# ConvNeXt block with response normalization and a low-rank channel gate

A Trainium2 kernel in Tile, and a series of changes to it. Each change is traced through the code, then its result is given.

The first phase runs 48 rounds of eight channels: TensorE computes the 7x7 depthwise convolution from `tmat` and `xts` in four row tiles, each into its own PSUM bank of `pcs`, while the spare columns of those banks (`ends`) take small products of the weights. `settle` adds the bias on ScalarE (in the last round, half of it on VectorE), transposes on VectorE into `yt`, sums `pcs` into `acc`, and adds the squares into `ssum` on GpSimd; `yt` is then stored to `yd` in DRAM. Beside the convolution, the rounds scale and center the first weight matrix in `ws` and write signed sums of weight blocks to `u1d` and `u2d`. Each image is then read back from `yd` (the last 16 channels of image 0 are copied from `yt` directly) and passes through the two block-combined matrix products, the activation, the response normalization and the gate. `keep` fixes the program order of the instructions it wraps, and the framework adds the semaphores for data dependencies and the slots of each tile pool.

## The inputs

The reference program's inputs, by name, type and shape:

~~~text
x: float32 [32, 384, 28, 28]
L0_conv_dw_w: float32 [384, 1, 7, 7]
L0_conv_dw_b: float32 [384]
L0_conv_ln_g: float32 [384]
L0_conv_ln_b: float32 [384]
L0_conv_w1: float32 [384, 1536]
L0_conv_b1: float32 [1536]
L0_conv_grn_g: float32 [1536]
L0_conv_grn_b: float32 [1536]
L0_conv_w2: float32 [1536, 384]
L0_conv_b2: float32 [384]
L1_conv_W1: float32 [8, 384]
L1_conv_W2_1: float32 [8, 48]
L1_conv_W2_2: float32 [8]
L1_conv_W3: float32 [8, 384]
L1_conv_Wfc: float32 [384, 24]
~~~

## The kernel

This version passes the check below. Parts that the changes do not touch are left out, as marked.

~~~python
from contextlib import ExitStack
from itertools import product
import concourse.bass as bass
import concourse.tile as tile
from concourse import mybir
from concourse.masks import make_identity
from concourse._compat import with_exitstack
F32 = mybir.dt.float32
AF = mybir.ActivationFunctionType
ALU = mybir.AluOpType
AX = mybir.AxisListType
P = 128
C = 384
CB = C // P
FF = 4 * C
FB = FF // P
HW = 28
NT = HW * HW
NH = NT // 2
RH = HW // 2
R = 8
EPS = 1e-6
NQD = 4
RQ = HW // NQD
PW = 32
YR = RQ * HW
YP = RQ * PW
S0 = HW - 4
FL = 8 * PW
TC = 2 * NQD
NK = C // TC
NWARM = 54
ROWS_IN = (0, 1, 2, 3, -1, 4, -2, 5, -3, 6)
FORMS = (
# ... lines 35 to 45 left out
UPSTEPS = (
# ... lines 47 to 62 left out
FIRST_UP = (
# ... lines 64 to 79 left out
NS = len(UPSTEPS)
PLACE = {step[0]: i for i, step in enumerate(UPSTEPS)}
KT = FB // 3
SUMS = (
# ... lines 84 to 123 left out
STEPS = (
# ... lines 125 to 163 left out
UPPARTS = (("A", 0, "+20-21"), ("B", 3, "+10-11"), ("C", 3, "+00+9B"))
PARTS = (
# ... lines 166 to 176 left out
SCALED = (1, 3, 2, 0)
ND = len(STEPS)
KD = FB // 4
NQ4 = NT // 4
SLOTS = 15
UD = 2
TURNED = 10
UG = 5
def terms(text):
    return [
        (1 if text[i] == "+" else -1, int(text[i + 1]), text[i + 2])
        for i in range(0, len(text), 3)
    ]
@with_exitstack
def convnext_gate_kernel(
# ... lines 192 to 196 left out
    w1: bass.AP,
    fvec: bass.AP,
    w2: bass.AP,
    aw: bass.AP,
    w22: bass.AP,
    wfcT: bass.AP,
    out: bass.AP,
):
    nc = tc.nc
    B = x.shape[0]
    const = ctx.enter_context(tc.tile_pool(name="const", bufs=1))
    dram = ctx.enter_context(tc.tile_pool(name="dram", bufs=1, space=bass.MemoryType.DRAM))
    smp = ctx.enter_context(tc.tile_pool(name="smp", bufs=3))
    fs = [dram.tile([P + 1, FL], F32, name=f"fs_{cb}") for cb in range(CB)]
    yd = dram.tile([P, C, YP], F32, name="yd")
    rsd = dram.tile([P, YR], F32, name="rsd")
    u1d = dram.tile([KT, P, NS, P], F32, name="u1d")
    u2d = dram.tile([ND // UD, P, UD * KD * P], F32, name="u2d")
    ident = const.tile([P, P], F32, name="ident")
    make_identity(nc, ident)
    NV = 5 * CB + 3 * FB
    vecs = const.tile([P, NV], F32, name="vecs")
    dwb_t, lng_t, lnb_t, b2_t, w21_t = (vecs[:, i * CB : (i + 1) * CB] for i in range(5))
    b1_t, gg_t, gb_t = (vecs[:, 5 * CB + i * FB : 5 * CB + (i + 1) * FB] for i in range(3))
    b1f = const.tile([P, FB], F32, name="b1f")
    ones_f = const.tile([P, P], F32, name="ones_f")
    nc.gpsimd.memset(ones_f, 1.0)
    NQ = 3 * CB
    gate = const.tile([P, NQ, R], F32, name="gate")
    fct = const.tile([P, CB, NQ, R], F32, name="fct")
    stats = const.tile([P, NQD * YR + 2 * YP], F32, name="stats")
    ssum = stats[:, : NQD * YR]
    acc = stats[:, NQD * YR :]
    dws = const.tile([P, 1], F32, name="dws")
    nc.gpsimd.memset(stats, 0.0)
    eps_t = const.tile([P, 1], F32, name="eps_t")
    nc.gpsimd.memset(eps_t, EPS)
    yip = ctx.enter_context(tc.tile_pool(name="yip", bufs=1))
    yis = {}
    ws = const.tile([P, CB * FF], F32, name="ws")
    NU1 = 6
    u1_tiles = []
    def load_u1(t, i, pin=False):
        n = len(u1_tiles) % NU1
        w = ws[:, n * UG * P : (n + 1) * UG * P].rearrange("p (g c) -> p g c", c=P)
        ins = nc.sync.dma_start(w, u1d[t, :, i : i + UG, :])
        if pin:
            tc.keep_in_program_order(ins)
        u1_tiles.append(w)
        return w
    first_u1 = {}
    NA = len(FORMS) - 1
    room = const.tile([P, CB * NT + NA * NH], F32, name="room")
    room_acc = room[:, : CB * NT].rearrange("p (k n) -> p k n", k=CB)
    room_af = room[:, CB * NT :].rearrange("p (i n) -> p i n", n=NH)
    x_tiles, accs, feats, rbs = {}, {}, {}, {}
    ssqs, gscs, gates, ys, ops = {}, {}, {}, {}, {}
    last_u2 = []
    EARLY_G = (0, 1)
    def load_y(b):
        yi = yis[b] = yip.tile([P, CB, NQD, YP], F32, tag="yi", name=f"yi_{b}")
        with tc.issue_after(last_u2[-1]) if last_u2 else ExitStack():
            for cb in range(CB):
                ins = load_y_part(b, yi, cb, 0, P)
                if b == 1:
                    tc.keep_in_program_order(ins)
        if b > 1:
            load_rb(b)
    def load_rb(b):
        if b == 0:
            rb = d_room[:, : NQD * YR].rearrange("p (q n) -> p q n", n=YR)
        else:
            rb = rbp.tile([P, NQD, YR], F32, tag="rb", name=f"rb_{b}")
        rbs[b] = rb
        ins = nc.sync.dma_start(
            rb,
            bass.AP(
                tensor=rsd.tensor,
                offset=rsd.offset + b * YR,
                ap=[[0, P], [B * YR, NQD], [1, YR]],
            ),
        )
        if b <= 1:
            tc.keep_in_program_order(ins)
    def load_y_part(b, yi, cb, p0, p1):
        return nc.sync.dma_start(
            yi[p0:p1, cb],
            yd.rearrange("(q b) c n -> b c q n", b=B)[b, cb * P + p0 : cb * P + p1],
        )
    def rows(v):
        return v.rearrange("p q (k w) -> p (q k) w", w=PW)[:, :, :HW]
    def flat(v):
        return v.rearrange("p q n -> p (q n)")
    def normed(b, cbs=range(CB)):
        if b not in accs:
            accs[b] = (
                xp.tile([P, CB, NT], F32, tag="x", name=f"acc_{b}") if b == 1 else room_acc
# ... lines 294 to 303 left out
    def affine(eng, out, in_, mul, add):
        if eng is nc.vector:
            eng.tensor_scalar(out, in_, mul, add, ALU.mult, ALU.add)
        else:
            eng.activation(out, in_, AF.Identity, bias=add, scale=mul)
    def forms_up(b, names=None, eng=nc.gpsimd):
        if b not in feats:
            acc = accs.pop(b)
            o = feats[b] = {
                f"{k}{'ab'[h]}": acc[:, k, h * NH : (h + 1) * NH]
# ... lines 314 to 317 left out
            if b == 1:
                n = -(-ns * NH // (KD * NQ4))
                reserved.extend(slots[SLOTS - n :])
                del slots[SLOTS - n :]
                aft = d_room[:, (SLOTS - n) * KD * NQ4 :]
                af = [aft[:, n * NH : (n + 1) * NH] for n in range(ns)]
            else:
# ... lines 325 to 328 left out
        for name, place, in0, in1, op in FORMS:
            if names and name not in names:
                continue
            if name != "w":
# ... lines 333 to 337 left out
    with ExitStack() as one:
        tp = one.enter_context(tc.tile_pool(name="tp", bufs=1))
        ufp = one.enter_context(tc.tile_pool(name="ufp", bufs=6))
        ycp = one.enter_context(tc.tile_pool(name="ycp", bufs=3))
        yep = one.enter_context(tc.tile_pool(name="yep", bufs=2))
        sqp = one.enter_context(tc.tile_pool(name="sqp", bufs=2))
        pscs = [
            one.enter_context(tc.tile_pool(name=f"psc{i}", bufs=4, space=bass.MemoryType.PSUM))
# ... lines 346 to 348 left out
        def bank1(name, other=0):
            return pscs[(n_now + other) % 2].tile([P, 512], F32, tag="pc", name=name)
        scr = yip.tile([P, CB, NQD, YP], F32, tag="yi", name="scr")
        scr = scr.rearrange("p k q n -> p (k q n)")
        nscr = 0
        def scratch(shape, parts=P):
            nonlocal nscr
            n = 1
            for d in shape:
                n *= d
            t = scr[:parts, nscr : nscr + n]
            nscr += n
            if len(shape) == 1:
                return t
            names = "abc"[: len(shape)]
            return t.rearrange(
                f"p ({' '.join(names)}) -> p {' '.join(names)}", **dict(zip(names, shape))
            )
        keep = tc.keep_in_program_order
        NXI, NXT, NT2 = 3, 6, 3
        NN = RQ * B
        XR, TR = 2, 4
        XW = XR * 2 * NT + PW - HW
        xis = [
            room[:, CB * NT : CB * NT + XW] if n == 0 else tp.tile([P, XW], F32, name=f"xi_{n}")
            for n in range(NXI)
        ]
        xts = [tp.tile([P, HW, PW], F32, name=f"xt_{n}") for n in range(NXT)]
        tmat = [tp.tile([P, PW + TR * 2 * FL], F32, name=f"tmat_{n}") for n in range(NT2)]
        lr = tp.tile([P, CB, 2], F32, name="lr")
        mcol = tp.tile([P, FB], F32, name="mcol")
        dwb = tp.tile([P, C], F32, name="dwb")
        dww = scratch([CB, 49])
        tab = scratch([CB, FL])
        awt = scratch([2, CB, R])
        w22b = scratch([R])
        wfc = scratch([C])
        grp = scratch([CB, R])
        grp_a = scratch([CB, R])
        vrows = scratch([P])
        zrow = scratch([FL], 1)
        def load_x(m, rounds=None):
            r0, r1 = rounds or (0, XR)
            for q in (0, 2, 1, 3) if m < NXI else range(NQD):
                eng = nc.scalar if m < NXI and q >= 2 else nc.sync
                base = x[:1, TC * (XR * m + r0) + 2 * q, :]
                keep(
                    eng.dma_start(
                        xis[m % NXI][
                            PW * q : PW * (q + 1),
                            PW - HW + r0 * 2 * NT : PW - HW + r1 * 2 * NT,
                        ],
                        bass.AP(
                            tensor=base.tensor,
                            offset=base.offset,
                            ap=[[C * NT, B], [TC * NT, r1 - r0], [1, 2 * NT]],
                        ),
                    )
                )
        def load_t(m, rounds=None, qs=(0, 2, 1, 3)):
            r0, r1 = rounds or (0, TR)
            cb, r = divmod((m * TR + r0) * TC, P)
            for q in qs:
                keep(
                    nc.sync.dma_start(
# ... lines 414 to 416 left out
                        bass.AP(
                            tensor=fs[cb].tensor,
                            offset=fs[cb].offset + (r + 2 * q) * FL,
                            ap=[[1, PW], [TC * FL, r1 - r0], [1, 2 * FL]],
                        ),
                    )
                )
        nc.scalar.dma_start(dww, dw_w.rearrange("(cb p) t -> p cb t", p=P))
        load_x(0, (0, 1))
        nc.vector.memset(tab, 0.0)
        nc.vector.memset(zrow, 0.0)
        for t in (wfc, vrows):
            nc.gpsimd.memset(t, 0.0)
        for t in xis:
            nc.gpsimd.memset(t[:, : PW - HW], 0.0)
        for t in tmat:
            nc.gpsimd.memset(t[:, :PW], 0.0)
        def sequences(cb):
            keep(
                nc.vector.tensor_copy(
                    tab[:, cb, S0 : S0 + 7 * PW].rearrange("p (y x) -> p y x", x=PW)[:, :, :7],
                    dww[:, cb, :].rearrange("p (y x) -> p y x", x=7)[:, ::-1, ::-1],
                )
            )
            keep(
                nc.scalar.dma_start(fs[cb][:P, :], tab[:, cb, :])
            )
            keep(nc.scalar.dma_start(fs[cb][P:, :], zrow))
        def turn_x(n):
            src = xis[n // XR % NXI]
            for g in range(2):
                v = src[:, (n % XR * 2 + g) * NT + PW - 1 :]
                keep(
                    nc.vector.transpose(
                        xts[(2 * n + g) % NXT],
                        bass.AP(
                            tensor=v.tensor,
                            offset=v.offset,
                            ap=[v.ap[0], [HW, HW], [-1, PW]],
                        ),
                    )
                )
        sequences(0)
        load_t(0, (0, 1))
        load_x(0, (1, 2))
        nc.scalar.dma_start(dwb, cvec[0:1, :].broadcast_to([P, C]))
        for g in range(2):
            warmth = bank1(f"warmth_{g}")
            for i in range(NWARM // 2):
                keep(nc.tensor.matmul(warmth[:, :P], ones_f, ones_f, start=True, stop=True))
        turn_x(0)
        load_t(0, (1, TR))
        for i in range(XR):
            load_x(1, (i, i + 1))
        turn_x(1)
        w1r = ws.rearrange("p (k f) -> p k f", f=FF)
        w1v = ws.rearrange("p (k t m c) -> p t k m c", t=KT, m=3, c=P)
        w2v = ws.rearrange("p (t k m c) -> p t k m c", t=KD, k=4, c=P)
        U1, U2, U2E = 13, 26, NK - 3
        stores = []
        SG = 24
        def kept(op):
            return lambda *args, **kw: keep(op(*args, **kw))
        def gate_weights(ends):
            kept(nc.vector.tensor_scalar)(gate[:, :CB, :], awt[:, 0], 1.0 / NT, None, ALU.mult)
            kept(nc.vector.tensor_copy)(gate[:, 2 * CB :, :], awt[:, 1])
            for cb in range(CB):
                kept(nc.vector.tensor_scalar)(
                    grp[:, cb, :], w22b, w21_t[:, cb : cb + 1], None, ALU.mult
                )
            G = C // R
            kept(nc.gpsimd.affine_select)(
                out=grp_a, in_=grp, pattern=[[P, CB], [-G, R]], compare_op=ALU.is_ge,
                fill=0.0, base=0, channel_multiplier=1,
            )
            kept(nc.gpsimd.affine_select)(
                out=gate[:, CB : 2 * CB, :], in_=grp_a, pattern=[[-P, CB], [G, R]],
                compare_op=ALU.is_ge, fill=0.0, base=G - 1, channel_multiplier=-1,
            )
            for cb in range(CB):
                kept(nc.vector.tensor_copy)(
                    fct[:, cb].rearrange("p (v q) r -> p v q r", v=3),
                    ends[cb][:, : 3 * R]
                    .rearrange("p (v r) -> p v r", v=3)
                    .unsqueeze(2)
                    .to_broadcast([P, 3, CB, R]),
                )
        pair = {}
        shared = {}
        held = tp.tile([P, 4, KD * P], F32, name="held")
        homes = {
            **{("u1", k): room[:, (i + 1) * KT * P : (i + 2) * KT * P] for i, k in enumerate("ABC")},
            **{("u2", k): room[:, i * KD * P : (i + 1) * KD * P] for i, k in enumerate("CGBDEJ")},
            **{("u2", k): held[:, i] for i, k in enumerate("AHFI")},
        }
        def blocks(which, wv, text):
            todo = sorted(terms(text), key=lambda x: (-x[0], x[1] == 9))
            return [
                (sg, shared[which, k] if m == 9 else wv[:, :, int(k), m, :]) for sg, m, k in todo
            ]
        def summed(t, blks):
            if len(blks) > 1 and blks[0][0] > 0:
                (_, a), (sg, c) = blks[:2]
                keep(nc.gpsimd.tensor_tensor(t, a, c, ALU.add if sg > 0 else ALU.subtract))
                blks = blks[2:]
            else:
                keep(nc.scalar.activation(t, blks[0][1], AF.Identity, scale=float(blks[0][0])))
                blks = blks[1:]
            for sg, blk in blks:
                keep(nc.gpsimd.tensor_tensor(t, t, blk, ALU.add if sg > 0 else ALU.subtract))
        def part_w(which, wv, name, text):
            t = homes[which, name].rearrange("p (t c) -> p t c", c=P)
            summed(t, blocks(which, wv, text))
            shared[which, name] = t
        def form_w(name, wv, text, to, dst=()):
            if not dst or dst[0] == 0:
                pair["t"] = ufp.tile([P, UD * KD, P], F32, tag="uf", name=name)
            n = wv.shape[1]
            at = dst[0] * n if dst else 0
            t = pair["t"][:, at : at + n, :]
            summed(t, blocks(name[:2], wv, text))
            if not dst:
                stores.append((n_now + 2, to, t))
            elif dst[0] == UD - 1:
                stores.append((n_now + (3 if n_now < NK - 6 else 2), to, pair["t"]))
        def end_product(dst, w, v):
            keep(
                nc.tensor.matmul(dst, w, v, start=False, stop=True, skip_group_check=True)
            )
        def center_sums(pb):
            for n in range(FB):
                for cb in range(CB):
                    end_product(
                        pb[:, 2 * n : 2 * n + 2], w1r[:, cb, n * P : (n + 1) * P], lr[:, cb]
                    )
        means = room[:, : 4 * P]
        def center_means(g):
            pm = bank1(f"pm_{g}", 1)
            for i in range(4):
                f = 4 * g + i
                keep(
                    nc.tensor.matmul(
                        pm[:, i * P : (i + 1) * P], mcol[:, f : f + 1].to_broadcast([P, P]),
                        ident, start=True, stop=True,
                    )
                )
            keep(nc.scalar.activation(means, pm, AF.Identity))
        def center_w(g):
            for cb in range(CB):
                w = w1r[:, cb, 4 * g * P : 4 * (g + 1) * P]
                keep(
                    nc.vector.scalar_tensor_tensor(
                        w, w, lng_t[:, cb : cb + 1], means, ALU.mult, ALU.add
                    )
                )
        def raw1(cb):
            load(
                ws.rearrange("p (cb f) -> p cb f", f=FF)[:, cb],
                w1[cb * P : (cb + 1) * P, :],
            )
        def raw2(i):
            load(
                ws.rearrange("p (fb c) -> p fb c", c=C)[:, 4 * i : 4 * i + 4],
                w2[4 * i * P : (4 * i + 4) * P, :].rearrange("(fb p) c -> p fb c", p=P),
            )
        def load(dst, src):
            keep(nc.sync.dma_start(dst, src))
        def vectors():
            load(vrows[: 5 * CB], cvec.rearrange("v (cb p) -> (v cb) p", p=P))
            load(vrows[5 * CB : NV], fvec.rearrange("v (fb p) -> (v fb) p", p=P))
        def gate_rows():
            for v in range(2):
                load(awt[:, v], aw[v].rearrange("(cb p) r -> p cb r", p=P))
        loads = {n: [] for n in range(NK)}
        for n, f, *args in (
            (0, load_x, 2, (0, 1)), (0, load_x, 2, (1, 2)),
            (1, load_t, 1), (3, vectors),
            (2, load_x, 3, (0, 1)), (2, load_x, 3, (1, 2)),
            (3, load_x, 4, (0, 1)), (3, load_x, 4, (1, 2)),
            (13, gate_rows), (14, load, wfc[: 3 * R], wfcT), (15, load, w22b, w22.broadcast_to([P, R])),
            (4, load_t, 2), *((5 + i, raw1, i) for i in range(CB)),
            *((k - 5, load_x, k // XR, (k % XR, k % XR + 1)) for k in range(5 * XR, NK)),
            *(
                (TR * m - 6 + q, load_t, m, None, (q,))
                for m in range(3, NK // TR)
                for q in range(NQD)
            ),
            *((U2 - 3 + i, raw2, i) for i in range(3)),
        ):
            loads[n].append((f, args))
        def conv(n, pcs):
            t = tmat[n // TR % NT2]
            first, last = ROWS_IN[0], ROWS_IN[-1]
            for rows_in in (ROWS_IN[:NQD + 2], ROWS_IN[NQD + 2 : NQD + 4], ROWS_IN[NQD + 4 :]):
                for i, g, q in product(rows_in, range(2), range(NQD)):
                    xt = xts[(2 * n + g) % NXT]
                    j0, j1 = (0, NQD) if -2 < i < NQD + 1 else (0, i + 4) if i < 0 else (i - 3, NQD)
                    k0, k1 = max(0, -i + NQD - 1) // NQD, min(RQ, RQ - i // NQD)
                    m0 = PW + (n % TR * 2 + g) * FL + PW * (3 - i + j0)
                    keep(
                        nc.tensor.matmul(
                            pcs[q][PW * j0 : PW * j1, g * NN + k0 * PW : g * NN + k1 * PW],
                            t[PW * q : PW * q + HW, m0 : m0 + PW * (j1 - j0)],
                            xt[PW * q : PW * q + HW, i + NQD * k0 : i + NQD * (k1 - 1) + 1 : NQD, :],
                            start=(i == first and g == 0), stop=(i == last and g == 1),
                            skip_group_check=True,
                        )
                    )
        def settle(n, pcs, yt):
            ye = yep.tile([P, NQD, 2, NN], F32, tag="ye", name=f"ye_{n}")
            last = n == NK - 1
            for q in range(NQD):
                for g in range(2):
                    c = TC * n + 2 * q + g
                    dst, src = ye[:, q, g, :], pcs[q][:, g * NN : (g + 1) * NN]
                    if last and q >= 2:
                        keep(nc.vector.tensor_scalar(dst, src, dwb[:, c : c + 1], None, ALU.add))
                    else:
                        keep(
                            nc.scalar.activation(
                                dst, src, AF.Identity, bias=dwb[:, c : c + 1], scale=1.0
                            )
                        )
            def sums():
                for q in range(NQD):
                    keep(nc.vector.tensor_tensor(acc, acc, pcs[q][:, : 2 * NN], ALU.add))
            if not last:
                sums()
            for h in range(2):
                keep(
                    nc.vector.transpose(
                        yt[:, 2 * h : 2 * h + 2].rearrange("p q g (k w) -> p (q g k) w", w=PW),
                        ye[:, 2 * h : 2 * h + 2].rearrange("p q g (k b) -> p (q g k) b", b=PW),
                    )
                )
            yv = yt.rearrange("p q g (k w) -> p (q g k) w", w=PW)[:, :, :HW]
            if last:
                sums()
            if n >= NK - 2:
                direct(n, yt)
            sq = sqp.tile([P, TC * YR], F32, tag="sq", name=f"sq_{n}")
            keep(nc.scalar.activation(sq.rearrange("p (k w) -> p k w", w=HW), yv, AF.Square))
            for h in range(2):
                keep(
                    nc.gpsimd.tensor_tensor(
                        ssum, ssum, sq[:, h * NQD * YR : (h + 1) * NQD * YR], ALU.add
                    )
                )
        def direct(n, yt):
            c0 = (TC * n) % P
            for h in range(NQD):
                keep(
                    (nc.scalar if n == NK - 1 else nc.sync).dma_start(
                        yis[0][c0 : c0 + TC, CB - 1, h, :],
                        yt[h * B : h * B + 1].rearrange("p q g n -> p (q g) n"),
                    )
                )
        def first_image(cb):
            keep(
                nc.scalar.activation(
                    room_acc[:, cb].rearrange("p (k w) -> p k w", w=HW), rows(yis[0][:, cb]),
                    AF.Identity,
                )
            )
        accs[0] = room_acc
        for n in range(NK):
# ... lines 683 to 685 left out
            if n == NK - 2:
                warm = smp.tile([P, 1], F32, tag="warm", name="warm", bufs=1)
                nc.scalar.activation(warm, eps_t, AF.Sqrt)
            if n == NK - 1:
                for i in (UG, 2 * UG, 0):
                    for t in range(2):
                        first_u1[t, i // UG] = load_u1(t, i)
            pcs = [bank1(f"pc_{n}_{q}") for q in range(NQD)]
            conv(n, pcs)
            ends = [p[:, 2 * NN :] for p in pcs]
            if n == 6:
                end_product(ends[0][:, :NV], vrows, ident[:, :NV])
            if n == 9:
                center_sums(ends[0])
            if n == SG:
                for cb in range(CB):
                    end_product(
                        ends[cb][:, : 3 * R], wfc[:, cb * P : (cb + 1) * P],
                        ident[:, : 3 * R],
                    )
            if 10 <= n < 10 + CB:
                center_means(n - 10)
            yt = ycp.tile([P, NQD, 2, YP], F32, tag="yc", name=f"yt_{n}")
            if n + 2 < NK:
                turn_x(n + 2)
            settle(n, pcs, yt)
            if n == 6:
                keep(nc.vector.tensor_copy(vecs, ends[0][:, :NV]))
                keep(nc.vector.tensor_copy(lr[:, :, 0], lnb_t))
                keep(nc.vector.tensor_scalar(lr[:, :, 1], lng_t, -1.0 / C, None, ALU.mult))
            if n == 9:
                pbv = ends[0][:, : 2 * FB].rearrange("p (f v) -> p f v", v=2)
                keep(nc.vector.tensor_tensor(b1f, pbv[:, :, 0], b1_t, ALU.add))
                keep(nc.vector.tensor_copy(mcol, pbv[:, :, 1]))
            if 10 <= n < 10 + CB:
                center_w(n - 10)
            for h in range(2):
                c0 = TC * n + NQD * h
                keep(
                    nc.scalar.dma_start(
                        yd[:, c0 : c0 + NQD, :],
                        yt[:, 2 * h : 2 * h + 2].rearrange("p q g n -> p (q g) n"),
                    )
                )
            while stores and stores[0][0] <= n:
                _, dst, u = stores.pop(0)
                keep(nc.sync.dma_start(dst, u))
            if 2 <= n < CB + 1:
                sequences(n - 1)
            if n == NK - 11:
                yis[0] = yip.tile([P, CB, NQD, YP], F32, tag="yi", name="yi_0")
            for cb in range(CB):
                if n == (NK - 11, NK - 9, NK - 3)[cb]:
                    load_y_part(0, yis[0], cb, 0, P - (2 * TC if cb == CB - 1 else 0))
                if n == (NK - 7, NK - 6, NK)[cb]:
                    first_image(cb)
            if n == NK - 3:
                forms_up(0, ("q", "t", "u", "w"))
            if n == SG:
                gate_weights(ends)
                keep(nc.vector.tensor_reduce(dws, dwb, AX.X, ALU.add))
            for which, wv, n0, parts in (("u1", w1v, U1, UPPARTS), ("u2", w2v, U2, PARTS)):
                for name, r, text in parts:
                    if n == n0 - 1 + r:
                        part_w(which, wv, name, text)
            for i in range(NS):
                if n == U1 + i // 2:
                    form_w(
                        f"u1_{i}", w1v, UPSTEPS[i][1], u1d[:, :, i, :].rearrange("t p c -> p t c")
                    )
            for i in range(ND):
                if n == U2 + i * (U2E - U2) // ND:
                    form_w(
                        f"u2_{i}", w2v, STEPS[i][1],
# ... lines 760 to 765 left out
    up2 = ctx.enter_context(tc.tile_pool(name="up2", bufs=1))
    NU2 = 5
    u2_tiles = [up2.tile([P, UD * KD * P], F32, name=f"u2_{i}") for i in range(NU2 - 1)]
    u2_tiles.append(ws[:, NU1 * UG * P :])
    rbp = ctx.enter_context(tc.tile_pool(name="rbp", bufs=1))
    tep = ctx.enter_context(tc.tile_pool(name="tep", bufs=2))
    yps = [ctx.enter_context(tc.tile_pool(name=f"yp{i}", bufs=1)) for i in range(2)]
    xp = ctx.enter_context(tc.tile_pool(name="xp", bufs=2))
    dp = ctx.enter_context(tc.tile_pool(name="dp", bufs=1))
    d_room = dp.tile([P, SLOTS * KD * NQ4], F32, name="d_room")
    all_slots = [
        d_room[:, i * KD * NQ4 : (i + 1) * KD * NQ4].rearrange("p (t n) -> p t n", n=NQ4)
        for i in range(SLOTS)
    ]
    slots, reserved = list(all_slots), []
    pszs = [
        ctx.enter_context(tc.tile_pool(name=f"psz{i}", bufs=4, space=bass.MemoryType.PSUM))
# ... lines 783 to 785 left out
    def bank(name):
        nonlocal nbanks
        nbanks += 1
        return pszs[(nbanks - 1) // 4 % 2].tile([P, 512], F32, tag="pz", name=name)
    def load_x(b):
        xt = x_tiles[b] = xp.tile([P, CB, NT], F32, tag="x", name=f"x_{b}")
        nc.sync.dma_start(xt, x[b].rearrange("(cb p) n -> p cb n", p=P))
    def run(hooks, key):
        for fn in hooks.get(key, ()):
            fn()
    def gelu(b, f):
        y = ys[b][:, f, :]
        ins = nc.scalar.activation(y, y, AF.Gelu, bias=b1f[:, f : f + 1], scale=1.0)
        if b == 0:
            tc.keep_in_program_order(ins)
    def stretch(f, eng):
        y = ys[0][:, f, :]
        tc.keep_in_program_order(eng.tensor_tensor(y, y, flat(rbs[0]), ALU.mult))
    def square(b, f, eng=nc.scalar):
        if f == 0:
            ssqs[b] = smp.tile([P, FB], F32, tag="ssq", name=f"ssq_{b}")
        y, to = ys[b][:, f, :], ssqs[b][:, f : f + 1]
        if eng is nc.vector:
            tc.keep_in_program_order(
                eng.scalar_tensor_tensor(
                    room[:, :NT], y, 1.0, y, ALU.mult, ALU.mult, accum_out=to
                )
            )
# ... lines 814 to 819 left out
    def up(b, hooks):
        o = feats.pop(b)
        ym = ys[b] = yps[b % 2].tile([P, FB, NT], F32, tag="y", name=f"y_{b}")
        wts, banks, zs = {}, {}, {}
        for t2 in range(0, KT, 2):
# ... lines 825 to 827 left out
            for i, (opnd, bk, first, acts) in enumerate(steps):
                for t in (t2, t2 + 1):
                    g, gi = divmod(PLACE[opnd], UG)
                    if (t, g) not in wts:
                        wts[t, g] = first_u1.pop((t, g), None) or load_u1(t, g * UG, b <= 1)
                    if i == 0:
                        zs[t] = {
# ... lines 835 to 838 left out
                        zs[t]["E"] = tep.tile([P, NH], F32, tag="te", name=f"te_{b}_{t}")
                    z = zs[t]
                    if (t, bk) not in banks:
                        banks[t, bk] = bank(f"ph_{b}_{t}_{bk}")
                    ins = nc.tensor.matmul(
# ... lines 844 to 867 left out
    def finish(part):
# ... lines 869 to 887 left out
        elif part == 0:
            for n in (2 * YR, YR):
                keep(
                    nc.gpsimd.tensor_tensor(
                        ssum[:, :n], ssum[:, :n], ssum[:, n : 2 * n], ALU.add
                    )
# ... lines 894 to 905 left out
    def grn(b):
        ssq = ssqs.pop(b)
        gx = smp.tile([P, FB], F32, tag="gx", name=f"gx_{b}")
        nc.scalar.activation(gx, ssq, AF.Sqrt)
        gs = smp.tile([P, 1], F32, tag="gs", name=f"gs_{b}")
# ... lines 911 to 913 left out
        ge = smp.tile([P, 1], F32, tag="ge", name=f"ge_{b}")
        nc.vector.tensor_scalar(ge, pg[:, 0:1], 1.0 / FF, EPS, ALU.mult, ALU.add)
        gr = smp.tile([P, 1], F32, tag="gr", name=f"gr_{b}")
        nc.vector.reciprocal(gr, ge)
        gn = smp.tile([P, FB], F32, tag="gn", name=f"gn_{b}")
        nc.vector.scalar_tensor_tensor(gn, gx, gr, gg_t, ALU.mult, ALU.mult)
        gsc = gscs[b] = smp.tile([P, FB], F32, tag="gsc", name=f"gsc_{b}")
        nc.vector.tensor_scalar(gsc, gn, 1.0, None, ALU.add)
    def scale(b, f, eng=nc.scalar):
        y = ys[b][:, f, :]
        affine(eng, y, y, gscs[b][:, f : f + 1], gb_t[:, f : f + 1])
        scaled[b, f % 4] = scaled.get((b, f % 4), 0) + 1
    LENT_SUMS = ("s1", "s5", "s6")
# ... lines 927 to 929 left out
    def sums(b):
        if b not in ops:
            yv = ys[b].rearrange("p (t k) n -> p t k n", k=4)
            o = {
                f"{k}{'abcd'[q]}": (yv[:, :, k, q * NQ4 : (q + 1) * NQ4], False)
                for k in range(4)
                for q in range(4)
            }
            spare = last_spare if b >= B - 2 else []
            if b >= max(1, B - 2):
                n = KD * NQ4
                if b == B - 2:
                    more = yip.tile([P, CB, NQD, YP], F32, tag="yi", name="more")
                    more = more.rearrange("p k q n -> p (k q n)")
                else:
                    more = room
                spare += [
                    more[:, i * n : (i + 1) * n].rearrange("p (t n) -> p t n", n=NQ4)
                    for i in range(more.shape[1] // n)
                ]
            ops[b] = o, dict(USES), spare, list(SUMS)
        o, uses, spare, todo = ops[b]
        while todo:
            name, a, sign, c = todo[0]
            if any(x[0] != "s" and scaled.get((b, int(x[0])), 0) < KD for x in (a, c)):
                return
            if slots:
                d = slots.pop(0), True
            elif spare:
                d = spare.pop(0), False
            else:
                alone = [x for x in (a, c) if uses[x] == 1]
                if not alone:
                    return
                d = o[alone[0]]
                uses[alone[0]] += 1
            todo.pop(0)
            eng = nc.vector if b == 0 and name in LENT_SUMS else nc.gpsimd
            tc.keep_in_program_order(
                eng.tensor_tensor(d[0], o[a][0], o[c][0], ALU.add if sign == "+" else ALU.subtract)
            )
            o[name] = d
            for x in (a, c):
                used(b, x)
    def used(b, name):
        o, uses, spare, _ = ops[b]
        uses[name] -= 1
        if uses[name] == 0:
            place, shared = o[name]
            (slots if shared else spare).append(place)
    def down(b, hooks):
        xt = x_tiles.pop(b)
        sums(b)
        o, _, _, todo = ops[b]
        st = smp.tile([P, NQ], F32, tag="st", name=f"st_{b}")
        stq = smp.tile([P, 3, CB, 4], F32, tag="stq", name=f"stq_{b}")
        left, acc_left = {}, {}
        for step in STEPS:
            acc_left[step[2]] = acc_left.get(step[2], 0) + 1
            for _, m, h in terms(step[3]):
                left[m, h] = left.get((m, h), 0) + 1
        pending = "after sums" in hooks
        banks = {}
        for i, (opnd, _, bk, reads) in enumerate(STEPS):
            if i % UD == 0:
                wt = u2_tiles[(b * (ND // UD) + i // UD) % NU2]
                last_u2.append(nc.sync.dma_start(wt, u2d[i // UD]).ins)
                wt = wt.rearrange("p (u t c) -> p u t c", u=UD, c=P)
            first = bk not in banks
            if first:
                banks[bk] = bank(f"pz_{b}_{bk}")
# ... lines 1001 to 1043 left out
    def gate_store(b):
# ... lines 1045 to 1047 left out
        zt = smp.tile([P, NQ, R], F32, tag="zt", name=f"zt_{b}", bufs=1)
# ... lines 1049 to 1053 left out
        lt = smp.tile([P, CB, n], F32, tag="lt", name=f"lt_{b}", bufs=1)
# ... lines 1055 to 1058 left out
        lg = smp.tile([P, CB], F32, tag="lg", name=f"lg_{b}")
# ... lines 1060 to 1068 left out
    HF = FB // 2
    V, A = nc.vector, nc.scalar
    order = [4 * t + k for k in SCALED for t in range(KD)]
    first_outs = [3 * (t2 + t) + m for t2 in (0, 2) for m in range(3) for t in range(2)]
    def adder():
        hooks = {}
        def at(step, fn, *args):
            hooks.setdefault(step, []).append(lambda: fn(*args))
        return hooks, at
    def squared(b):
        return 0 if b == 1 else HF if b in (0, B - 1) else HF // 2
# ... lines 1080 to 1126 left out
        def part(i):
            return i * ND // 15
# ... lines 1129 to 1178 left out
def kernel(**inputs):
# ... lines 1180 to 1182 left out
    def arr(name):
        return np.asarray(inputs[name])
    x = arr("x")
    B = x.shape[0]
# ... lines 1187 to 1202 left out
    args = [
        nc.dram_tensor(k, v.shape, mybir.dt.from_np(v.dtype), kind="ExternalInput").ap()
        for k, v in arrays.items()
    ]
    args.append(nc.dram_tensor("out_0", (B, C, NT), F32, kind="ExternalOutput").ap())
# ... lines 1208 to 1212 left out
~~~

## The check

Each version is built for the chip and then run in the instruction-level simulator with its race detector on. The run must end, and the outputs must be finite and agree with the reference within bounds. A version can fail by a data race (a PSUM bank conflict among them), a semaphore race, a deadlock, NaN or inf, wrong values, a read of memory that it has not written, or a refusal by the build. The simulator fills memory that was never written with NaN and refuses most reads of bytes that still belong to an earlier tile. Tile gives a tile its slot at its first write; tiles of one tag take their slots in the order in which the code first writes them, while other ready work may be reordered; a deadlock over slots is found when the kernel is built.

## Change 1, to the kernel above

~~~diff
--- before.py
+++ after.py
@@ -382,10 +382,10 @@
         tab = scratch([CB, FL])
         awt = scratch([2, CB, R])
         w22b = scratch([R])
-        wfc = scratch([C])
+        wfc = scratch([C], 3 * R)
         grp = scratch([CB, R])
         grp_a = scratch([CB, R])
-        vrows = scratch([P])
+        vrows = scratch([P], NV)
         zrow = scratch([FL], 1)
         def load_x(m, rounds=None):
             r0, r1 = rounds or (0, XR)
@@ -425,8 +425,6 @@
         load_x(0, (0, 1))
         nc.vector.memset(tab, 0.0)
         nc.vector.memset(zrow, 0.0)
-        for t in (wfc, vrows):
-            nc.gpsimd.memset(t, 0.0)
         for t in xis:
             nc.gpsimd.memset(t[:, : PW - HW], 0.0)
         for t in tmat:
@@ -506,8 +504,10 @@
         held = tp.tile([P, 4, KD * P], F32, name="held")
         homes = {
             **{("u1", k): room[:, (i + 1) * KT * P : (i + 2) * KT * P] for i, k in enumerate("ABC")},
-            **{("u2", k): room[:, i * KD * P : (i + 1) * KD * P] for i, k in enumerate("CGBDEJ")},
-            **{("u2", k): held[:, i] for i, k in enumerate("AHFI")},
+            **{("u2", k): room[:, i * KD * P : (i + 1) * KD * P] for i, k in enumerate("CGBDE")},
+            **{("u2", k): held[:, i] for i, k in enumerate("AHF")},
+            ("u2", "I"): held[:, 3],
+            ("u2", "J"): held[:, 3],
         }
         def blocks(which, wv, text):
             todo = sorted(terms(text), key=lambda x: (-x[0], x[1] == 9))
@@ -583,7 +583,7 @@
             keep(nc.sync.dma_start(dst, src))
         def vectors():
             load(vrows[: 5 * CB], cvec.rearrange("v (cb p) -> (v cb) p", p=P))
-            load(vrows[5 * CB : NV], fvec.rearrange("v (fb p) -> (v fb) p", p=P))
+            load(vrows[5 * CB :], fvec.rearrange("v (fb p) -> (v fb) p", p=P))
         def gate_rows():
             for v in range(2):
                 load(awt[:, v], aw[v].rearrange("(cb p) r -> p cb r", p=P))
@@ -593,7 +593,7 @@
             (1, load_t, 1), (3, vectors),
             (2, load_x, 3, (0, 1)), (2, load_x, 3, (1, 2)),
             (3, load_x, 4, (0, 1)), (3, load_x, 4, (1, 2)),
-            (13, gate_rows), (14, load, wfc[: 3 * R], wfcT), (15, load, w22b, w22.broadcast_to([P, R])),
+            (13, gate_rows), (14, load, wfc, wfcT), (15, load, w22b, w22.broadcast_to([P, R])),
             (4, load_t, 2), *((5 + i, raw1, i) for i in range(CB)),
             *((k - 5, load_x, k // XR, (k % XR, k % XR + 1)) for k in range(5 * XR, NK)),
             *(
@@ -694,14 +694,14 @@
             conv(n, pcs)
             ends = [p[:, 2 * NN :] for p in pcs]
             if n == 6:
-                end_product(ends[0][:, :NV], vrows, ident[:, :NV])
+                end_product(ends[0][:, :NV], vrows, ident[:NV, :NV])
             if n == 9:
                 center_sums(ends[0])
             if n == SG:
                 for cb in range(CB):
                     end_product(
                         ends[cb][:, : 3 * R], wfc[:, cb * P : (cb + 1) * P],
-                        ident[:, : 3 * R],
+                        ident[: 3 * R, : 3 * R],
                     )
             if 10 <= n < 10 + CB:
                 center_means(n - 10)
~~~

The change cuts `wfc` and `vrows` to the partitions their loads fill, narrows the `ident` operands to match, drops both memsets, and homes u2 parts "I" and "J" in `held[:, 3]`. Two things are to be checked: whether the last read of "I" comes before "J" is written there, and whether both `end_product` operands cover the same, fully written partitions.

`("u2", "I")` and `("u2", "J")` now name the same 384 columns of `held`. `part_w` writes them in rounds `n0 - 1 + r` with `n0` = `U2` = 26, but the entries of `PARTS` and `STEPS` are not printed, so the order of I's last read is not settled here. What fails does not need it.

`vrows` has 51 partitions, its loads fill 15 + 36, and `ident[:NV, :NV]` has 51. `wfc` has 24, its load fills them, and `ident[: 3 * R, : 3 * R]` has 24. The operands match and are written.

The height of `wfc` is the fault. `conv` reads `t[PW * q : PW * q + HW]`, 28 rows from partition 32q, and writes `pcs[q]`, so the bank of `pcs[1]` is written from row tile 1. At `n == SG`, `cb` = 1, 24 rows from partition 0 make row tile 0 write `ends[1]`, columns 448 to 511 of that bank. The Trainium skill, "PSUM — Partial Sum Buffer", says different row tiles of one mode collide in one bank and quadrant unless software orders them. `keep` gives issue order only, and no data dependency puts a wait between them.

Verdict: it fails with a data race.

Result: the version failed with a data race.

~~~text
PsumBankConflict: PSUM bank conflict (core 0): PE WRITE(pc_24_1_3089) and the earlier PE WRITE(pc_24_1_3089) both use PSUM bank 3, partitions 0-31, and nothing orders them: the earlier instruction is PE instruction #2069 and engine PE is only synchronized with PE instructions through #1943. PSUM collision: two Tensor Engine matmuls from different row tiles (stationary operands at SBUF partitions 32 and 0, tiling mode 32x128) write the same PSUM bank quadrant (partitions 0-127 and 0-127) without ordering. The PE array runs different row tiles of one tiling mode concurrently; on trn2 this is NRT error 1004 (PSUM_COLLISION) at 4 or more fp32 columns per matmul and silently wrong sums at 1-2 columns. Order the two with a semaphore wait, or put them on different banks. (neuron-cc's scheduler fences such pairs, in a pass concourse does not run; Tile serializes the accesses to each PSUM bank.)
[cut]
~~~

## Change 2, to the kernel above

~~~diff
--- before.py
+++ after.py
@@ -472,7 +472,7 @@
         w1r = ws.rearrange("p (k f) -> p k f", f=FF)
         w1v = ws.rearrange("p (k t m c) -> p t k m c", t=KT, m=3, c=P)
         w2v = ws.rearrange("p (t k m c) -> p t k m c", t=KD, k=4, c=P)
-        U1, U2, U2E = 13, 26, NK - 3
+        U1, U2, U2E = 15, 28, NK - 3
         stores = []
         SG = 24
         def kept(op):
@@ -543,8 +543,9 @@
             keep(
                 nc.tensor.matmul(dst, w, v, start=False, stop=True, skip_group_check=True)
             )
-        def center_sums(pb):
-            for n in range(FB):
+        NC, FC = 10, 3
+        def center_sums(g, pb):
+            for n in range(g * FC, (g + 1) * FC):
                 for cb in range(CB):
                     end_product(
                         pb[:, 2 * n : 2 * n + 2], w1r[:, cb, n * P : (n + 1) * P], lr[:, cb]
@@ -594,7 +595,7 @@
             (2, load_x, 3, (0, 1)), (2, load_x, 3, (1, 2)),
             (3, load_x, 4, (0, 1)), (3, load_x, 4, (1, 2)),
             (13, gate_rows), (14, load, wfc[: 3 * R], wfcT), (15, load, w22b, w22.broadcast_to([P, R])),
-            (4, load_t, 2), *((5 + i, raw1, i) for i in range(CB)),
+            (4, load_t, 2), *((7 + i, raw1, i) for i in range(CB)),
             *((k - 5, load_x, k // XR, (k % XR, k % XR + 1)) for k in range(5 * XR, NK)),
             *(
                 (TR * m - 6 + q, load_t, m, None, (q,))
@@ -662,6 +663,14 @@
                         ssum, ssum, sq[:, h * NQD * YR : (h + 1) * NQD * YR], ALU.add
                     )
                 )
+            for h in range(2):
+                c0 = TC * n + NQD * h
+                keep(
+                    nc.scalar.dma_start(
+                        yd[:, c0 : c0 + NQD, :],
+                        yt[:, 2 * h : 2 * h + 2].rearrange("p q g n -> p (q g) n"),
+                    )
+                )
         def direct(n, yt):
             c0 = (TC * n) % P
             for h in range(NQD):
@@ -695,8 +704,8 @@
             ends = [p[:, 2 * NN :] for p in pcs]
             if n == 6:
                 end_product(ends[0][:, :NV], vrows, ident[:, :NV])
-            if n == 9:
-                center_sums(ends[0])
+            if NC <= n < NC + FB // FC:
+                center_sums(n - NC, ends[0])
             if n == SG:
                 for cb in range(CB):
                     end_product(
~~~

The change splits `center_sums` over rounds 10 to 13, moves `raw1`, `U1` and `U2` two rounds later, and adds `yd` stores to `settle`. Two things are to be checked: whether the columns of `ends[0]` that `b1f` and `mcol` take at `n == 9` are written by then, and whether `center_w` rescales `ws` only after `center_sums` has read those columns.

The block under `if n == 9:` that reads `pbv` is untouched: it adds `pbv[:, :, 0]` to `b1_t` for `b1f` and copies `pbv[:, :, 1]` into `mcol`, with `pbv` the first 2 * 12 = 24 columns of `ends[0]`. `ends[0]` starts at column `2 * NN` = 448 of round 9's `pcs[0]`. `conv` writes columns `g * NN + k0 * PW` up to `g * NN + k1 * PW`, which end at 448. The other writer, `center_sums`, now runs for `NC <= n < NC + FB // FC`, rounds 10 to 13, each on that round's own banks. In round 9 columns 448 to 471 have no writer, and the add for `b1f` reads them first.

`center_w(n - 10)` stays in rounds 10 to 12 and rescales four blocks each time, while `center_sums` reads three. Round 10 rescales blocks 0 to 3, and round 11 then reads 3 to 5, block 3 already scaled. That order is broken too, but one round and more after the read in round 9. On a chip `b1f` and `mcol` would take leftover PSUM data.

Verdict: it reads memory that it has not written, or goes out of bounds.

Result: the version read memory that it had not written, or went out of bounds.

~~~text
RuntimeError: Attempt to read data for psum tensor pc_9_0_1288 (id: 39) accessed memory that's uninitialized
~~~

## Change 3, to the kernel above

~~~diff
--- before.py
+++ after.py
@@ -472,7 +472,7 @@
         w1r = ws.rearrange("p (k f) -> p k f", f=FF)
         w1v = ws.rearrange("p (k t m c) -> p t k m c", t=KT, m=3, c=P)
         w2v = ws.rearrange("p (t k m c) -> p t k m c", t=KD, k=4, c=P)
-        U1, U2, U2E = 13, 26, NK - 3
+        U1, U2, U2E = 15, 28, NK - 3
         stores = []
         SG = 24
         def kept(op):
@@ -543,8 +543,9 @@
             keep(
                 nc.tensor.matmul(dst, w, v, start=False, stop=True, skip_group_check=True)
             )
-        def center_sums(pb):
-            for n in range(FB):
+        NC, FC = 10, 3
+        def center_sums(g, pb):
+            for n in range(g * FC, (g + 1) * FC):
                 for cb in range(CB):
                     end_product(
                         pb[:, 2 * n : 2 * n + 2], w1r[:, cb, n * P : (n + 1) * P], lr[:, cb]
@@ -594,7 +595,7 @@
             (2, load_x, 3, (0, 1)), (2, load_x, 3, (1, 2)),
             (3, load_x, 4, (0, 1)), (3, load_x, 4, (1, 2)),
             (13, gate_rows), (14, load, wfc[: 3 * R], wfcT), (15, load, w22b, w22.broadcast_to([P, R])),
-            (4, load_t, 2), *((5 + i, raw1, i) for i in range(CB)),
+            (4, load_t, 2), *((7 + i, raw1, i) for i in range(CB)),
             *((k - 5, load_x, k // XR, (k % XR, k % XR + 1)) for k in range(5 * XR, NK)),
             *(
                 (TR * m - 6 + q, load_t, m, None, (q,))
@@ -637,11 +638,11 @@
                                 dst, src, AF.Identity, bias=dwb[:, c : c + 1], scale=1.0
                             )
                         )
+            if late:
+                late.pop()()
             def sums():
                 for q in range(NQD):
                     keep(nc.vector.tensor_tensor(acc, acc, pcs[q][:, : 2 * NN], ALU.add))
-            if not last:
-                sums()
             for h in range(2):
                 keep(
                     nc.vector.transpose(
@@ -650,16 +651,29 @@
                     )
                 )
             yv = yt.rearrange("p q g (k w) -> p (q g k) w", w=PW)[:, :, :HW]
-            if last:
-                sums()
+            sums()
             if n >= NK - 2:
                 direct(n, yt)
+            if n < NK - 2:
+                late.append(lambda: squares_out(n, yt, yv))
+            else:
+                squares_out(n, yt, yv)
+        late = []
+        def squares_out(n, yt, yv):
             sq = sqp.tile([P, TC * YR], F32, tag="sq", name=f"sq_{n}")
             keep(nc.scalar.activation(sq.rearrange("p (k w) -> p k w", w=HW), yv, AF.Square))
             for h in range(2):
                 keep(
                     nc.gpsimd.tensor_tensor(
                         ssum, ssum, sq[:, h * NQD * YR : (h + 1) * NQD * YR], ALU.add
+                    )
+                )
+            for h in range(2):
+                c0 = TC * n + NQD * h
+                keep(
+                    nc.scalar.dma_start(
+                        yd[:, c0 : c0 + NQD, :],
+                        yt[:, 2 * h : 2 * h + 2].rearrange("p q g n -> p (q g) n"),
                     )
                 )
         def direct(n, yt):
@@ -695,16 +709,16 @@
             ends = [p[:, 2 * NN :] for p in pcs]
             if n == 6:
                 end_product(ends[0][:, :NV], vrows, ident[:, :NV])
-            if n == 9:
-                center_sums(ends[0])
+            if NC <= n < NC + FB // FC:
+                center_sums(n - NC, ends[0])
             if n == SG:
                 for cb in range(CB):
                     end_product(
                         ends[cb][:, : 3 * R], wfc[:, cb * P : (cb + 1) * P],
                         ident[:, : 3 * R],
                     )
-            if 10 <= n < 10 + CB:
-                center_means(n - 10)
+            if NC + 2 <= n < NC + 2 + CB:
+                center_means(n - NC - 2)
             yt = ycp.tile([P, NQD, 2, YP], F32, tag="yc", name=f"yt_{n}")
             if n + 2 < NK:
                 turn_x(n + 2)
@@ -713,20 +727,15 @@
                 keep(nc.vector.tensor_copy(vecs, ends[0][:, :NV]))
                 keep(nc.vector.tensor_copy(lr[:, :, 0], lnb_t))
                 keep(nc.vector.tensor_scalar(lr[:, :, 1], lng_t, -1.0 / C, None, ALU.mult))
-            if n == 9:
-                pbv = ends[0][:, : 2 * FB].rearrange("p (f v) -> p f v", v=2)
-                keep(nc.vector.tensor_tensor(b1f, pbv[:, :, 0], b1_t, ALU.add))
-                keep(nc.vector.tensor_copy(mcol, pbv[:, :, 1]))
-            if 10 <= n < 10 + CB:
-                center_w(n - 10)
-            for h in range(2):
-                c0 = TC * n + NQD * h
+            if NC <= n < NC + FB // FC:
+                fs_now = slice((n - NC) * FC, (n - NC + 1) * FC)
+                pbv = ends[0][:, : 2 * FB].rearrange("p (f v) -> p f v", v=2)[:, fs_now]
+                keep(nc.vector.tensor_copy(mcol[:, fs_now], pbv[:, :, 1]))
                 keep(
-                    nc.scalar.dma_start(
-                        yd[:, c0 : c0 + NQD, :],
-                        yt[:, 2 * h : 2 * h + 2].rearrange("p q g n -> p (q g) n"),
-                    )
-                )
+                    nc.vector.tensor_tensor(b1f[:, fs_now], pbv[:, :, 0], b1_t[:, fs_now], ALU.add)
+                )
+            if NC + 2 <= n < NC + 2 + CB:
+                center_w(n - NC - 2)
             while stores and stores[0][0] <= n:
                 _, dst, u = stores.pop(0)
                 keep(nc.sync.dma_start(dst, u))
~~~

The change spreads `center_sums` and its readers over later rounds and defers each round's squares and `yd` stores into the next `settle` for `n < NK - 2`. Two things are to be checked: whether `center_w` rescales only columns of `ws` that `center_sums` has already read, and whether every `yd` row that `load_y_part` reads is stored before that load is issued.

`center_sums(n - NC, ends[0])` reads three blocks a round: 0 to 2 in round 10, 3 to 5 in 11, 6 to 8 in 12, 9 to 11 in 13. `center_w(n - NC - 2)` rescales blocks 0 to 3 in round 12, 4 to 7 in 13, 8 to 11 in 14, each time after any `center_sums` of that round in the code. Every rescaled block has been read, so this place holds.

The `yd` stores now sit in `squares_out`. For `n < NK - 2`, rounds 0 to 45, it goes into `late`, and `late.pop()()` runs it inside the next round's `settle`. Round 45's stores, channels 360 to 367, are therefore issued in round 46. The load for `cb` = 2 is issued at `n` = NK - 3 = 45 with `p1` = 128 - 16 = 112, so it reads channels 256 to 367.

When that load is issued in round 45, after `settle`, rounds 32 to 44 have stored 104 of its 112 rows. The last eight, 8 * 4 * 224 elements of image 0, are still unwritten, and the load carries them into `yis[0]`.

Verdict: it produces NaN or inf.

Result: the version produced NaN or inf.

~~~text
NonfiniteError: yd_66 has 7168 nan elements, 7.142857142857142%
~~~

## Change 4, to the kernel above

~~~diff
--- before.py
+++ after.py
@@ -472,7 +472,7 @@
         w1r = ws.rearrange("p (k f) -> p k f", f=FF)
         w1v = ws.rearrange("p (k t m c) -> p t k m c", t=KT, m=3, c=P)
         w2v = ws.rearrange("p (t k m c) -> p t k m c", t=KD, k=4, c=P)
-        U1, U2, U2E = 13, 26, NK - 3
+        U1, U2, U2E = 15, 28, NK - 3
         stores = []
         SG = 24
         def kept(op):
@@ -543,8 +543,9 @@
             keep(
                 nc.tensor.matmul(dst, w, v, start=False, stop=True, skip_group_check=True)
             )
-        def center_sums(pb):
-            for n in range(FB):
+        NC, FC = 10, 3
+        def center_sums(g, pb):
+            for n in range(g * FC, (g + 1) * FC):
                 for cb in range(CB):
                     end_product(
                         pb[:, 2 * n : 2 * n + 2], w1r[:, cb, n * P : (n + 1) * P], lr[:, cb]
@@ -594,7 +595,7 @@
             (2, load_x, 3, (0, 1)), (2, load_x, 3, (1, 2)),
             (3, load_x, 4, (0, 1)), (3, load_x, 4, (1, 2)),
             (13, gate_rows), (14, load, wfc[: 3 * R], wfcT), (15, load, w22b, w22.broadcast_to([P, R])),
-            (4, load_t, 2), *((5 + i, raw1, i) for i in range(CB)),
+            (4, load_t, 2), *((7 + i, raw1, i) for i in range(CB)),
             *((k - 5, load_x, k // XR, (k % XR, k % XR + 1)) for k in range(5 * XR, NK)),
             *(
                 (TR * m - 6 + q, load_t, m, None, (q,))
@@ -637,11 +638,11 @@
                                 dst, src, AF.Identity, bias=dwb[:, c : c + 1], scale=1.0
                             )
                         )
+            if late:
+                late.pop()()
             def sums():
                 for q in range(NQD):
                     keep(nc.vector.tensor_tensor(acc, acc, pcs[q][:, : 2 * NN], ALU.add))
-            if not last:
-                sums()
             for h in range(2):
                 keep(
                     nc.vector.transpose(
@@ -650,10 +651,15 @@
                     )
                 )
             yv = yt.rearrange("p q g (k w) -> p (q g k) w", w=PW)[:, :, :HW]
-            if last:
-                sums()
+            sums()
             if n >= NK - 2:
                 direct(n, yt)
+            if n < NK - 3:
+                late.append(lambda: squares_out(n, yt, yv))
+            else:
+                squares_out(n, yt, yv)
+        late = []
+        def squares_out(n, yt, yv):
             sq = sqp.tile([P, TC * YR], F32, tag="sq", name=f"sq_{n}")
             keep(nc.scalar.activation(sq.rearrange("p (k w) -> p k w", w=HW), yv, AF.Square))
             for h in range(2):
@@ -695,16 +701,16 @@
             ends = [p[:, 2 * NN :] for p in pcs]
             if n == 6:
                 end_product(ends[0][:, :NV], vrows, ident[:, :NV])
-            if n == 9:
-                center_sums(ends[0])
+            if NC <= n < NC + FB // FC:
+                center_sums(n - NC, ends[0])
             if n == SG:
                 for cb in range(CB):
                     end_product(
                         ends[cb][:, : 3 * R], wfc[:, cb * P : (cb + 1) * P],
                         ident[:, : 3 * R],
                     )
-            if 10 <= n < 10 + CB:
-                center_means(n - 10)
+            if NC + 2 <= n < NC + 2 + CB:
+                center_means(n - NC - 2)
             yt = ycp.tile([P, NQD, 2, YP], F32, tag="yc", name=f"yt_{n}")
             if n + 2 < NK:
                 turn_x(n + 2)
@@ -713,20 +719,15 @@
                 keep(nc.vector.tensor_copy(vecs, ends[0][:, :NV]))
                 keep(nc.vector.tensor_copy(lr[:, :, 0], lnb_t))
                 keep(nc.vector.tensor_scalar(lr[:, :, 1], lng_t, -1.0 / C, None, ALU.mult))
-            if n == 9:
-                pbv = ends[0][:, : 2 * FB].rearrange("p (f v) -> p f v", v=2)
-                keep(nc.vector.tensor_tensor(b1f, pbv[:, :, 0], b1_t, ALU.add))
-                keep(nc.vector.tensor_copy(mcol, pbv[:, :, 1]))
-            if 10 <= n < 10 + CB:
-                center_w(n - 10)
-            for h in range(2):
-                c0 = TC * n + NQD * h
+            if NC <= n < NC + FB // FC:
+                fs_now = slice((n - NC) * FC, (n - NC + 1) * FC)
+                pbv = ends[0][:, : 2 * FB].rearrange("p (f v) -> p f v", v=2)[:, fs_now]
+                keep(nc.vector.tensor_copy(mcol[:, fs_now], pbv[:, :, 1]))
                 keep(
-                    nc.scalar.dma_start(
-                        yd[:, c0 : c0 + NQD, :],
-                        yt[:, 2 * h : 2 * h + 2].rearrange("p q g n -> p (q g) n"),
-                    )
-                )
+                    nc.vector.tensor_tensor(b1f[:, fs_now], pbv[:, :, 0], b1_t[:, fs_now], ALU.add)
+                )
+            if NC + 2 <= n < NC + 2 + CB:
+                center_w(n - NC - 2)
             while stores and stores[0][0] <= n:
                 _, dst, u = stores.pop(0)
                 keep(nc.sync.dma_start(dst, u))
~~~

The change spreads `center_sums` and its readers over later rounds, defers `squares_out` through `late` for `n < NK - 3`, and removes the `yd` stores from the main loop. Two things are to be checked: whether `mcol` holds the columns that each `center_means` reads, and whether every row of `yd` that `load_y_part` reads has been stored beforehand.

`mcol[:, fs_now]` takes three columns in each of rounds 10 to 13: 0 to 2, 3 to 5, 6 to 8, 9 to 11. `center_means(n - NC - 2)` reads four columns in each of rounds 12 to 14, before any copy of that round in the code. Round 12 needs 0 to 3, filled in rounds 10 and 11. Round 13 needs 4 to 7, filled by round 12. Round 14 needs 8 to 11, filled by round 13. This place holds.

The diff removes the `nc.scalar.dma_start` loop that wrote `yd[:, c0 : c0 + NQD, :]`. `squares_out` holds only the `AF.Square` activation and the two adds into `ssum`, and `direct` writes `yis[0]`, not `yd`. So `yd` is left with no store at all in the rounds.

At `n == NK - 11`, round 37, `load_y_part` for `cb` = 0 copies channels 0 to 127 of image 0 from `yd` into `yis[0]`: 128 * 4 * 224 elements, every one unwritten. The loads in rounds 39 and 45 have the same fault, but round 37 comes first. On a chip they would fetch whatever the DRAM held.

Verdict: it produces NaN or inf.

Result: the version produced NaN or inf.

~~~text
NonfiniteError: yd_66 has 114688 nan elements, 100%
~~~

## Change 5, to the kernel above

~~~diff
--- before.py
+++ after.py
@@ -472,7 +472,7 @@
         w1r = ws.rearrange("p (k f) -> p k f", f=FF)
         w1v = ws.rearrange("p (k t m c) -> p t k m c", t=KT, m=3, c=P)
         w2v = ws.rearrange("p (t k m c) -> p t k m c", t=KD, k=4, c=P)
-        U1, U2, U2E = 13, 26, NK - 3
+        U1, U2, U2E = 15, 28, NK - 3
         stores = []
         SG = 24
         def kept(op):
@@ -543,8 +543,9 @@
             keep(
                 nc.tensor.matmul(dst, w, v, start=False, stop=True, skip_group_check=True)
             )
-        def center_sums(pb):
-            for n in range(FB):
+        NC, FC = 10, 3
+        def center_sums(g, pb):
+            for n in range(g * FC, (g + 1) * FC):
                 for cb in range(CB):
                     end_product(
                         pb[:, 2 * n : 2 * n + 2], w1r[:, cb, n * P : (n + 1) * P], lr[:, cb]
@@ -594,7 +595,7 @@
             (2, load_x, 3, (0, 1)), (2, load_x, 3, (1, 2)),
             (3, load_x, 4, (0, 1)), (3, load_x, 4, (1, 2)),
             (13, gate_rows), (14, load, wfc[: 3 * R], wfcT), (15, load, w22b, w22.broadcast_to([P, R])),
-            (4, load_t, 2), *((5 + i, raw1, i) for i in range(CB)),
+            (4, load_t, 2), *((7 + i, raw1, i) for i in range(CB)),
             *((k - 5, load_x, k // XR, (k % XR, k % XR + 1)) for k in range(5 * XR, NK)),
             *(
                 (TR * m - 6 + q, load_t, m, None, (q,))
@@ -695,16 +696,16 @@
             ends = [p[:, 2 * NN :] for p in pcs]
             if n == 6:
                 end_product(ends[0][:, :NV], vrows, ident[:, :NV])
-            if n == 9:
-                center_sums(ends[0])
+            if NC <= n < NC + FB // FC:
+                center_sums(n - NC, ends[0])
             if n == SG:
                 for cb in range(CB):
                     end_product(
                         ends[cb][:, : 3 * R], wfc[:, cb * P : (cb + 1) * P],
                         ident[:, : 3 * R],
                     )
-            if 10 <= n < 10 + CB:
-                center_means(n - 10)
+            if NC + 2 <= n < NC + 2 + CB:
+                center_means(n - NC - 2)
             yt = ycp.tile([P, NQD, 2, YP], F32, tag="yc", name=f"yt_{n}")
             if n + 2 < NK:
                 turn_x(n + 2)
~~~

The change splits `center_sums` over rounds 10 to 13, starts `center_means` at round 12, and moves `raw1`, `U1` and `U2` two rounds later. Two things are to be checked: whether `center_w` finds in `means` the values of its own group, and whether the columns of `ends[0]` that `b1f` and `mcol` take at `n == 9` are written by then.

`means` is `room[:, : 4 * P]`, written by `center_means`, which now runs under `if NC + 2 <= n < NC + 2 + CB:`, rounds 12 to 14. `center_w(n - 10)` still runs in rounds 10 to 12. Rounds 10 and 11 scale groups 0 and 1 with a `means` that `center_means` has not filled, and round 12 scales group 2 with the means of group 0. No group finds its own values.

At `n == 9` the kept lines on `nc.vector` read `pbv`, 24 columns of `ends[0]`, first for `b1f` and then for `mcol`. `ends[0]` begins at column `2 * NN` = 448 of round 9's `pcs[0]`, and `conv` stops at column 448. Those columns belong to `center_sums`, whose calls now stand under `if NC <= n < NC + FB // FC:`, rounds 10 to 13, on later banks. In round 9 nothing writes them.

Both readers are VectorE instructions wrapped in `keep`, so round 9's add precedes round 10's `center_w`. The unwritten PSUM columns are met first; a chip would take leftovers there.

Verdict: it reads memory that it has not written, or goes out of bounds.

Result: the version read memory that it had not written, or went out of bounds.

~~~text
RuntimeError: Attempt to read data for psum tensor pc_9_0_1270 (id: 39) accessed memory that's uninitialized
~~~
